# A change to a kernel

A Trainium2 kernel in Tile. Each change is traced through the code before it is run; then its result is given, and at the end why.

## The reference

~~~python
import numpy as np
import jax
import jax.numpy as jnp
def _softmax(x, axis=-1):
    return jax.nn.softmax(x, axis=axis)
def _gelu(x):
    return jax.nn.gelu(x, approximate=True)
def _silu(x):
    return jax.nn.silu(x)
def _sigmoid(x):
    return jax.nn.sigmoid(x)
def _layernorm(x, axis=-1, eps=1e-05):
    m = jnp.mean(x, axis=axis, keepdims=True)
    v = jnp.var(x, axis=axis, keepdims=True)
    return (x - m) / jnp.sqrt(v + eps)
def _scatter_add(tgt, idx, src, axis=0):
    return tgt.at[idx].add(src)
def _segment_sum(src, seg, n):
    return jax.ops.segment_sum(src, seg, n)
kernel_name = 'mk_cond_resid_d1_seqx_r4_d36b50'
def setup_inputs(seed: int=0):
    np.random.seed(seed)
    _w = jnp.asarray
    def _rec_inputs():
        import jax
        import jax.numpy as jnp
        _rk = jax.random.key(seed)
        x = -0.0005207 + 1.001 * jax.random.normal(jax.random.fold_in(_rk, 1), (8, 512, 256), jnp.float32)
        _lenS = 512 - jax.random.randint(jax.random.fold_in(_rk, 7), (8,), 0, max(1, 512 // 4) + 1, jnp.int32)
        _lenS2 = 512 - jax.random.randint(jax.random.fold_in(_rk, 8), (8,), 0, max(1, 512 // 4) + 1, jnp.int32)
        fside_Bx8_0 = jax.random.uniform(jax.random.fold_in(_rk, 11), (8, 8), jnp.float32, 0.0, 0.556406)
        condB_sharedgateprob = jax.random.uniform(jax.random.fold_in(_rk, 12), (8,), jnp.float32, 0.0, 0.794948)
        return (x, fside_Bx8_0, condB_sharedgateprob)
    x, fside_Bx8_0, condB_sharedgateprob = _rec_inputs()
    def _L0_cond_setup():
        import jax, jax.numpy as jnp
        import numpy as np
        E, B, S, D, F = (8, 2, 256, 256, 1024)
        key = jax.random.key(seed)
        ks = jax.random.split(key, 9)
        sc_d = 1.0 / np.sqrt(D)
        sc_f = 1.0 / np.sqrt(F)
        hidden_states = jax.random.normal(ks[0], (B, S, D), dtype=jnp.float32)
        gating_probs = jax.nn.softmax(jax.random.normal(ks[1], (B, E), dtype=jnp.float32), axis=-1)
        shared_gate_prob = jax.nn.sigmoid(jax.random.normal(ks[2], (B, 1), dtype=jnp.float32))
        Wg = jax.random.normal(ks[3], (E, D, F), dtype=jnp.float32) * sc_d
        Wu = jax.random.normal(ks[4], (E, D, F), dtype=jnp.float32) * sc_d
        Wd = jax.random.normal(ks[5], (E, F, D), dtype=jnp.float32) * sc_f
        Sg = jax.random.normal(ks[6], (D, F), dtype=jnp.float32) * sc_d
        Su = jax.random.normal(ks[7], (D, F), dtype=jnp.float32) * sc_d
        Sd = jax.random.normal(ks[8], (F, D), dtype=jnp.float32) * sc_f
        return {'hidden_states': hidden_states, 'gating_probs': gating_probs, 'shared_gate_prob': shared_gate_prob, 'Wg': Wg, 'Wu': Wu, 'Wd': Wd, 'Sg': Sg, 'Su': Su, 'Sd': Sd}
    _L0_cond_all = _L0_cond_setup()
    _L0_cond_in = {k: v for k, v in _L0_cond_all.items() if k in ('Wg', 'Wu', 'Wd', 'Sg', 'Su', 'Sd')}
    del _L0_cond_all
    return {'x': x, 'fside_Bx8_0': fside_Bx8_0, 'condB_sharedgateprob': condB_sharedgateprob, 'L0_cond_Wg': _L0_cond_in['Wg'], 'L0_cond_Wu': _L0_cond_in['Wu'], 'L0_cond_Wd': _L0_cond_in['Wd'], 'L0_cond_Sg': _L0_cond_in['Sg'], 'L0_cond_Su': _L0_cond_in['Su'], 'L0_cond_Sd': _L0_cond_in['Sd']}
def reference(x, fside_Bx8_0, condB_sharedgateprob, L0_cond_Wg, L0_cond_Wu, L0_cond_Wd, L0_cond_Sg, L0_cond_Su, L0_cond_Sd):
    import jax
    import jax.numpy as jnp
    def _L0_cond_ref(hidden_states, gating_probs, shared_gate_prob, Wg, Wu, Wd, Sg, Su, Sd):
        import jax, jax.numpy as jnp
        import numpy as np
        E, B, S, D, F = (8, 2, 256, 256, 1024)
        h = hidden_states
        g = jnp.einsum('bsd,edf->ebsf', h, Wg)
        u = jnp.einsum('bsd,edf->ebsf', h, Wu)
        expert_outs = jnp.einsum('ebsf,efd->ebsd', jax.nn.silu(g) * u, Wd)
        expert_output = jnp.einsum('be,ebsd->bsd', gating_probs, expert_outs)
        shared = jnp.einsum('bsf,fd->bsd', jax.nn.silu(h @ Sg) * (h @ Su), Sd)
        sg = shared_gate_prob[:, :, None]
        return (1.0 - sg) * expert_output + sg * shared
    x = x + _L0_cond_ref(x, fside_Bx8_0, condB_sharedgateprob[:, None], L0_cond_Wg, L0_cond_Wu, L0_cond_Wd, L0_cond_Sg, L0_cond_Su, L0_cond_Sd)
    return x
~~~

## The kernel

This version passes the check below. Lines that stand in the diff are not repeated here, as marked.

~~~python
from contextlib import ExitStack
import concourse.bass as bass
import concourse.tile as tile
from concourse import mybir
from concourse.bass import ts
from concourse.masks import make_identity
from concourse._compat import with_exitstack
F32 = mybir.dt.float32
AF = mybir.ActivationFunctionType
ALU = mybir.AluOpType
PSUM = bass.MemoryType.PSUM
@with_exitstack
def kernel_body(
    ctx: ExitStack,
    tc: tile.TileContext,
    x: bass.AP,
    gates: bass.AP,
    shared_gate: bass.AP,
    Wg: bass.AP,
    Wu: bass.AP,
    Wd: bass.AP,
    Sg: bass.AP,
    Su: bass.AP,
    Sd: bass.AP,
    out: bass.AP,
):
    nc = tc.nc
    B, S, D = x.shape
    E, _, F = Wg.shape
    P = 128
    NT = S // P
    NE = E + 1
    NI = 4
    GRP = F // (NI * P)
# ... lines 35 to 42 stand in the diff
    upool = ctx.enter_context(tc.tile_pool(name="u", bufs=3))
# ... lines 44 to 57 stand in the diff
    )
    ps_g = ctx.enter_context(tc.tile_pool(name="ps_g", bufs=3, space=PSUM))
    ps_o = ctx.enter_context(tc.tile_pool(name="ps_o", bufs=1, space=PSUM))
    ident = const.tile([P, P], F32, name="ident")
    make_identity(nc, ident)
    gp = nc.gpsimd
    ve = nc.vector
    def weights(e):
        return (Wg[e], Wu[e], Wd[e]) if e < E else (Sg, Su, Sd)
    coef = const.tile([P, NE, B], F32, name="coef")
    gt = const.tile([P, B, E], F32, name="gt")
    sgt = const.tile([P, B], F32, name="sgt")
    def load_gates():
        nc.scalar.dma_start(
            gt.rearrange("p b e -> p (b e)"),
            gates.rearrange("b e -> (b e)").partition_broadcast(P),
        )
        nc.scalar.dma_start(sgt, shared_gate.partition_broadcast(P))
    def make_coef():
        rest = const.tile([P, B], F32, name="rest")
        gp.tensor_scalar(rest, sgt, -1.0, 1.0, ALU.mult, ALU.add)
        for e in range(E):
            gp.tensor_tensor(coef[:, e, :], gt[:, :, e], rest, ALU.mult)
        gp.tensor_copy(coef[:, E, :], sgt)
    scratch = {}
    back = {}
    made = []
# ... lines 85 to 92 stand in the diff
    def turn(bank, blocks):
        for t, block in enumerate(blocks):
            nc.tensor.transpose(bank[:, ts(t, P)], block, ident)
    def load_rows(pool, tag, b):
        rows = []
        for c in range(2):
            t = pool.tile([P, 2, D], F32, tag=tag, name=f"xin{b}_{c}")
            nc.sync.dma_start(
                t, x[b].rearrange("(p t) d -> p t d", t=NT)[:, 2 * c : 2 * c + 2, :]
            )
            rows.append(t)
        return rows
    def turn_x(h, pool, tag, loaded=None):
        rows = loaded or [load_rows(pool, tag, NI * h)]
        for i in range(NI):
            xt = xpool.tile([P, 2, S], F32, tag="x", name=f"x{h}_{i}")
            for n_, k in enumerate((0, 1) if CI[i] == 0.0 else (1, 0)):
                pt, n = new_po(f"ptx{h}_{i}_{k}", h > 0)
                turn(pt, [rows[i][t // 2][:, t % 2, ts(k, P)] for t in range(NT)])
                turned[n] = True
                if k == 1:
                    nc.scalar.copy(xt[:, 1], pt)
                elif CI[i] == 0.0:
                    ve.tensor_copy(xt[:, 0], pt)
                else:
                    ve.scalar_tensor_tensor(
                        xt[:, 0], xt[:, 1], -CI[i], pt, ALU.mult, ALU.add
                    )
                if n_ == 1:
                    xhub[h, i] = xt
# ... lines 123 to 128 stand in the diff
        v, b0, b1 = (
# ... lines 130 to 139 stand in the diff
            scratch[h, p] = dram.tile([P, 3, S], F32, tag=f"xs{h}_{p}", name=f"xs{h}_{p}")
            for k, t in enumerate(tiles):
                nc.sync.dma_start(scratch[h, p][:, k], t)
# ... lines 143 to 168 stand in the diff
            u.store.append((scratch[u.h, p], v, b))
        else:
            nc.sync.dma_start(b, scratch[u.h, p][:, 1:3])
        u.VB[p] = b
    def store_forms(u):
        for to, v, b in u.store:
            nc.sync.dma_start(to[:, 0], v)
            nc.sync.dma_start(to[:, 1:3], b)
        u.store = []
    def touch_banks():
        banks = [
            pool.tile([P, S], F32, tag=tag, name=f"touch{tag}{k}")
            for pool, tag, n in ((ps_g, "g0", 3), (ps_g, "g1", 3), (ps_o, "po0", 1), (ps_o, "po1", 1))
            for k in range(n)
        ]
        zero = zpool.tile([P, 2 * S], mybir.dt.bfloat16, tag="z", name="zero")[:, :S]
        ve.memset(zero, 0.0)
        warm = const.tile([P, 1], F32, name="warm")
        nc.scalar.activation(warm, ident[:, 0:1], AF.Silu)
        for bank in banks:
            nc.tensor.matmul(bank, zero[:, 0:P], zero, start=True, stop=True)
    class Unit:
        pass
    units = []
    for h in range(NH):
        for e in range(NE):
            for g in range(GRP):
                u = Unit()
                u.n, u.h, u.e, u.g = len(units), h, e, g
                u.opens = e == 0 and g == 0
                u.closes = e == NE - 1 and g == GRP - 1
# ... lines 200 to 206 stand in the diff
        for m in range(2):
            nc.sync.dma_start(
                t[:, m],
                weights(u.e)[m][:, ts(NI * u.g + i, P)].rearrange(
                    "(k p) f -> p k f", p=P
# ... lines 212 to 284 stand in the diff
        if m == 0:
            s = spool.tile([P, S], F32, tag="sg", name=f"sg{i}{j}_{u.name}")
            nc.scalar.activation(s, bank, AF.Silu)
# ... lines 288 to 295 stand in the diff
            u.h_[i, j] = t
    def P_step(u, i, m):
        bank = new_bank(u, m, f"c{i}{i}")
        u.bank[i, i, m] = bank
# ... lines 300 to 323 stand in the diff
            bank, u.at[i][:, m], xhub[u.h, i][:, 1],
# ... lines 325 to 354 stand in the diff
        )
        other = new_bank(u, m, f"c{i}{j}")
# ... lines 357 to 365 stand in the diff
            bank, u.W[p][:, r, m], u.VB[p][:, r],
            start=False, stop=True, skip_group_check=True,
        )
# ... lines 369 to 446 stand in the diff
        else:
            pt = ps_g.tile([P, S], F32, tag=f"g{r}", name=f"pto{b}_{r}")
        turn(pt, [block[:, ts(t, P)] for t in range(NT)])
        if h + 1 < NH:
            t = iopool.tile([P, S], F32, tag="to", name=f"to{b}_{r}", bufs=1)
            nc.scalar.copy(t, pt)
            gp.tensor_tensor(xr, t.rearrange("p (t d) -> p t d", t=NT), xr, ALU.add)
# ... lines 454 to 460 stand in the diff
        def differences(p):
            x_difference(u, p)
            w_difference(u, p)
        def sums(p):
            x_sums(u, p)
            w_sums(u, p)
        for p, make in ((0, w_difference), (0, w_sums), (1, w_difference), (1, w_sums)):
            make(u, p)
        if u.n:
            make_at(u, 3)
        w_difference(u, 2)
        ahead = ((0, x_difference), (0, x_sums), (1, x_difference), (1, x_sums), (2, x_difference))
        if u.n:
            for p, make in ahead:
                make(u, p)
        for kind, i in (
            ("Q", 0), ("P", 1), ("P", 2), ("Q", 1), ("Q", 2), ("P", 3), ("R", 0), ("Q", 3),
        ):
            if kind == "P" and i == 3:
                seed(u, 0)
            for m in range(2):
                if kind == "Q":
                    Q_step(u, i, m)
                elif kind == "P":
                    P_step(u, i, m)
# ... lines 486 to 491 stand in the diff
        for p in range(len(PAIRS)):
# ... lines 493 to 507 stand in the diff
                seed(u, p + 1)
            for m in range(2):
                if not last:
                    R1_step(u, p + 1, m)
# ... lines 512 to 534 stand in the diff
        tc.manual_schedule(engines=HAND | {mybir.EngineType.Activation})
    )
    load_gates()
# ... lines 538 to 546 stand in the diff
        P_step(units[0], 0, m)
    make_coef()
    for i in range(NI):
        make_at(units[0], i)
    behind, acc = iter(()), {}
    for u in units:
        final = u.closes
        nxt = units[u.n + 1] if u.n + 1 < len(units) else None
        g = gate_up(u, nxt)
# ... lines 556 to 572 stand in the diff
                    if nG >= 18 and nG % 3 == 0:
                        next(turning, None)
                    if nG in (33, 39, 45):
# ... lines 576 to 594 stand in the diff
            by_hand.close()
# ... lines 596 to 616 stand in the diff
    "fside_Bx8_0",
    "condB_sharedgateprob",
    "L0_cond_Wg",
    "L0_cond_Wu",
    "L0_cond_Wd",
    "L0_cond_Sg",
    "L0_cond_Su",
    "L0_cond_Sd",
]
_OUTS = [((8, 512, 256), "float32")]
def kernel(**inputs):
    import numpy as _np
    import concourse.bacc as _bacc
    import concourse.tile as _tile
    from concourse import mybir as _mybir
    from concourse.bass_utils import run_bass_kernel_spmd as _run
    nc = _bacc.Bacc("TRN2", target_bir_lowering=False, num_devices=1)
    arrays, args = {}, []
    for name in _INS:
        a = _np.ascontiguousarray(inputs[name])
        arrays[f"in_{name}_dram"] = a
        args.append(nc.dram_tensor(f"in_{name}_dram", a.shape, _mybir.dt.from_np(a.dtype), kind="ExternalInput").ap())
    for i, (shape, dtype) in enumerate(_OUTS):
        dt = _mybir.dt.from_np(_np.dtype(dtype))
        args.append(nc.dram_tensor(f"out_{i}_dram", shape, dt, kind="ExternalOutput").ap())
    with _tile.TileContext(nc) as tc:
        kernel_body(tc, *args)
    r = _run(nc, [arrays], core_ids=[0])
    got = tuple(r.results[0][f"out_{i}_dram"] for i in range(len(_OUTS)))
    return got[0]
~~~

## The check

Each version is built for the chip and then run in the instruction-level simulator with its race detector on. The run must end, and the outputs must be finite and agree with the reference within bounds. A version can fail by a data race, a semaphore race, a deadlock, NaN or inf, wrong values, a read of memory that it has not written, or a refusal by the build. The simulator fills memory that was never written with NaN and refuses most reads of bytes that still belong to an earlier tile. Tile gives a tile its slot at its first write; tiles of one tag take their slots in the order in which the code first writes them, while other ready work may be reordered; a deadlock over slots is found when the kernel is built.

## Change 1, to the kernel above

~~~diff
--- before.py
+++ after.py
@@ -35,8 +35,7 @@
     NH = B // NI
     CI = (0.0, 1.0, -1.0, 2.0)
     PAIRS = ((1, 0), (0, 2), (3, 0), (1, 2), (3, 1), (3, 2))
-    FBANK = 3
-    PLAIN = ()
+    OWN = (0, 1, 2, 3, 4, 5)
     const = ctx.enter_context(tc.tile_pool(name="const", bufs=1))
     wpool = ctx.enter_context(tc.tile_pool(name="w", bufs=5))
     atpool = ctx.enter_context(tc.tile_pool(name="at", bufs=3))
@@ -44,14 +43,15 @@
     xpool = ctx.enter_context(tc.tile_pool(name="xp", bufs=4))
     vpool = ctx.enter_context(tc.tile_pool(name="v", bufs=3))
     bpool = ctx.enter_context(tc.tile_pool(name="b", bufs=2))
-    ppool = ctx.enter_context(tc.tile_pool(name="p", bufs=16))
-    hapool = ctx.enter_context(tc.tile_pool(name="ha", bufs=10))
-    hbpool = ctx.enter_context(tc.tile_pool(name="hb", bufs=13))
-    tpool = ctx.enter_context(tc.tile_pool(name="t", bufs=6))
+    ppool = ctx.enter_context(tc.tile_pool(name="p", bufs=6))
+    ddpool = ctx.enter_context(tc.tile_pool(name="dd", bufs=8))
+    hpool = ctx.enter_context(tc.tile_pool(name="h", bufs=12))
+    sumpool = ctx.enter_context(tc.tile_pool(name="sum", bufs=8))
+    tpool = ctx.enter_context(tc.tile_pool(name="t", bufs=2))
     apool = ctx.enter_context(tc.tile_pool(name="ap", bufs=1))
     zpool = ctx.enter_context(tc.tile_pool(name="z", bufs=6))
     spool = ctx.enter_context(tc.tile_pool(name="s", bufs=4))
-    dpool = ctx.enter_context(tc.tile_pool(name="d", bufs=3))
+    dpool = ctx.enter_context(tc.tile_pool(name="d", bufs=2))
     iopool = ctx.enter_context(tc.tile_pool(name="io", bufs=2))
     dram = ctx.enter_context(
         tc.tile_pool(name="dram", bufs=1, space=bass.MemoryType.DRAM)
@@ -85,8 +85,11 @@
     xhub = {}
     turned = [False, False]
     po_next = [0]
+    held = [False, False]
     def new_po(name, turns=False):
         k = po_next[0]
+        if held[k]:
+            k = 1 - k
         if not turns:
             po_next[0] = 1 - k
         return ps_o.tile([P, S], F32, tag=f"po{k}", name=name), k
@@ -123,6 +126,11 @@
                     if len(rows) < NI:
                         rows.append(load_rows(pool, tag, NI * h + i + 1))
                 yield
+    def add_scaled(eng, out_, v, d, B):
+        if d == 1.0:
+            eng.tensor_tensor(out_, v, B, ALU.add)
+        else:
+            ve.scalar_tensor_tensor(out_, B, d, v, ALU.mult, ALU.add)
     def make_forms(h, p):
         i, j = PAIRS[p]
         d = CI[i] - CI[j]
@@ -130,10 +138,8 @@
             zpool.tile([P, S], F32, tag="z", name=f"f{k}{h}_{p}") for k in range(3)
         )
         ve.tensor_sub(v, xhub[h, i][:, 0], xhub[h, j][:, 0])
-        if d != 1.0:
-            nc.scalar.mul(v, v, 1.0 / d)
-        ve.tensor_add(b0, v, xhub[h, j][:, 1])
-        gp.tensor_tensor(b1, v, xhub[h, i][:, 1], ALU.add)
+        add_scaled(ve, b0, v, d, xhub[h, j][:, 1])
+        add_scaled(gp, b1, v, d, xhub[h, i][:, 1])
         made.append((h, p, (v, b0, b1)))
     def store_made():
         for h, p, tiles in made:
@@ -143,26 +149,20 @@
         made.clear()
     def x_difference(u, p):
         i, j = PAIRS[p]
-        if plain(u, p):
-            return
         v = vpool.tile([P, S], F32, tag="v", name=f"v{u.name}_{p}")
         if (u.h, p) not in scratch:
-            d = CI[i] - CI[j]
             ve.tensor_sub(v, xhub[u.h, i][:, 0], xhub[u.h, j][:, 0])
-            if d != 1.0:
-                nc.scalar.mul(v, v, 1.0 / d)
         else:
             nc.sync.dma_start(v, scratch[u.h, p][:, 0])
         u.V[p] = v
     def x_sums(u, p):
         i, j = PAIRS[p]
-        if plain(u, p):
-            return
+        d = CI[i] - CI[j]
         v = u.V[p]
         b = bpool.tile([P, 2, S], F32, tag="b", name=f"b{u.name}_{p}")
         if (u.h, p) not in scratch:
-            ve.tensor_add(b[:, 0], v, xhub[u.h, j][:, 1])
-            gp.tensor_tensor(b[:, 1], v, xhub[u.h, i][:, 1], ALU.add)
+            add_scaled(ve, b[:, 0], v, d, xhub[u.h, j][:, 1])
+            add_scaled(gp, b[:, 1], v, d, xhub[u.h, i][:, 1])
             scratch[u.h, p] = dram.tile(
                 [P, 3, S], F32, tag=f"xs{u.h}_{p}", name=f"xs{u.h}_{p}"
             )
@@ -200,7 +200,9 @@
                 u.name = f"{h}_{e}_{g}"
                 u.raw, u.at, u.U, u.W, u.V, u.VB = {}, {}, {}, {}, {}, {}
                 u.Ps, u.Ds, u.f, u.bank, u.h_ = {}, {}, {}, {}, {}
-                u.wd, u.T, u.sg, u.store = {}, {}, {}, []
+                u.sg, u.rows, u.cols, u.X, u.store = {}, {}, {}, {}, []
+                u.sums = []
+                u.ad, u.Ud, u.Wd = {}, {}, {}
                 units.append(u)
     def load_w(u, i):
         t = wpool.tile([P, 2, 2, P], F32, tag="w", name=f"w{u.name}_{i}")
@@ -212,73 +214,63 @@
                 ),
             )
         u.raw[i] = t
-    def scaled_sum(out_, s, a, b, sub):
-        if s in (1.0, -1.0):
-            if s == 1.0:
-                gp.tensor_tensor(out_, a, b, ALU.subtract if sub else ALU.add)
-            else:
-                assert not sub
-                gp.tensor_tensor(out_, b, a, ALU.subtract)
-        else:
-            nc.scalar.mul(out_, a, s)
-            gp.tensor_tensor(out_, out_, b, ALU.subtract if sub else ALU.add)
     def make_at(u, i):
         raw = u.raw[i]
         if CI[i] == 0.0:
             u.at[i] = raw[:, :, 1]
             return
         t = atpool.tile([P, 2, P], F32, tag="at", name=f"at{u.name}_{i}")
-        if CI[i] == 2.0 and (u.opens or units[u.n - 1].opens):
-            gp.tensor_tensor(t, raw[:, :, 0], raw[:, :, 1], ALU.add)
-            gp.tensor_tensor(t, t, raw[:, :, 0], ALU.add)
-            u.at[i] = t
-            return
-        scaled_sum(t, CI[i], raw[:, :, 0], raw[:, :, 1], False)
+        at_of(t, CI[i], raw[:, :, 0], raw[:, :, 1])
         u.at[i] = t
-    def plain(u, p):
-        return u.n == 0 and p in PLAIN
+    def at_of(t, c, a, A):
+        if c == -1.0:
+            gp.tensor_tensor(t, A, a, ALU.subtract)
+        else:
+            gp.tensor_tensor(t, a, A, ALU.add)
+            if c == 2.0:
+                gp.tensor_tensor(t, t, a, ALU.add)
+    def difference(U, p, at):
+        i, j = PAIRS[p]
+        d = CI[i] - CI[j]
+        gp.tensor_tensor(U, at[i], at[j], ALU.subtract)
+        if d != 1.0:
+            nc.scalar.mul(U, U, 1.0 / d)
     def w_difference(u, p):
-        i, j = PAIRS[p]
-        if plain(u, p):
-            return
         U = upool.tile([P, 2, P], F32, tag="u", name=f"u{u.name}_{p}")
-        gp.tensor_tensor(U, u.at[i], u.at[j], ALU.subtract)
+        difference(U, p, u.at)
         u.U[p] = U
     def w_sums(u, p):
         i, j = PAIRS[p]
-        d = CI[i] - CI[j]
-        if plain(u, p):
-            u.W[p] = []
-            for r, (k, c) in enumerate(((i, CI[j]), (j, CI[i]))):
-                a, A = u.raw[k][:, :, 0], u.raw[k][:, :, 1]
-                if c != 0.0:
-                    t = upool.tile([P, 2, P], F32, tag="u", name=f"m{u.name}_{p}_{r}")
-                    scaled_sum(t, c, a, A, False)
-                    A = t
-                u.W[p].append(A)
-            return
         W = bpool.tile([P, 2, 2, P], F32, tag="wb", name=f"wb{u.name}_{p}")
-        scaled_sum(W[:, 0], -d, u.raw[i][:, :, 0], u.U[p], False)
-        scaled_sum(W[:, 1], d, u.raw[j][:, :, 0], u.U[p], True)
+        gp.tensor_tensor(W[:, 0], u.U[p], u.raw[i][:, :, 0], ALU.subtract)
+        gp.tensor_tensor(W[:, 1], u.raw[j][:, :, 0], u.U[p], ALU.subtract)
         u.W[p] = W
-    def load_d(u, pairs):
-        for I in pairs:
-            t = dpool.tile([P, 2, D], F32, tag="wd", name=f"wd{u.name}_{I}")
-            r0 = (NI * u.g + 2 * I) * P
-            nc.sync.dma_start(
-                t,
-                weights(u.e)[2][r0 : r0 + 2 * P].rearrange("(c p) d -> p c d", p=P),
-            )
-            s = dpool.tile([P, 4, P], F32, tag="sd", name=f"sd{u.name}_{I}")
-            a11, a21 = t[:, 0, 0:P], t[:, 0, P : 2 * P]
-            a12, a22 = t[:, 1, 0:P], t[:, 1, P : 2 * P]
-            gp.tensor_tensor(s[:, 0], a21, a22, ALU.add)
-            gp.tensor_tensor(s[:, 1], s[:, 0], a11, ALU.subtract)
-            gp.tensor_tensor(s[:, 2], a11, a21, ALU.subtract)
-            gp.tensor_tensor(s[:, 3], a12, s[:, 1], ALU.subtract)
-            u.wd[I] = {
-                1: a11, 2: a12, 3: s[:, 3], 4: a22, 5: s[:, 0], 6: s[:, 1], 7: s[:, 2]
-            }
+    def load_d(u):
+        t = dpool.tile([P, NI, D], F32, tag="wd", name=f"wd{u.name}")
+        r0 = NI * u.g * P
+        nc.sync.dma_start(
+            t, weights(u.e)[2][r0 : r0 + NI * P].rearrange("(c p) d -> p c d", p=P)
+        )
+        u.raw_d = t
+    def make_ad(u):
+        t = dpool.tile([P, NI, P], F32, tag="ad", name=f"ad{u.name}")
+        for i in range(NI):
+            a, A = u.raw_d[:, i, 0:P], u.raw_d[:, i, P : 2 * P]
+            if CI[i] != 0.0:
+                at_of(t[:, i], CI[i], a, A)
+                A = t[:, i]
+            u.ad[i] = A
+    def d_forms(u, p):
+        lo, hi = sorted(PAIRS[p])
+        U = upool.tile([P, P], F32, tag="ud", name=f"ud{u.name}_{p}")
+        difference(U, p, u.ad)
+        W = upool.tile([P, 2, P], F32, tag="wd", name=f"wd{u.name}_{p}")
+        gp.tensor_tensor(
+            W, U.unsqueeze(1).to_broadcast([P, 2, P]),
+            u.raw_d[:, lo : hi + 1 : hi - lo, 0:P], ALU.subtract,
+        )
+        u.Ud[p] = U
+        u.Wd[p] = {lo: W[:, 0], hi: W[:, 1]}
     def new_bank(u, m, name):
         return ps_g.tile([P, S], F32, tag=f"g{m}", name=f"{name}{m}_{u.name}")
     def finish(u, m, i, j, bank):
@@ -288,8 +280,7 @@
             u.sg[i, j] = s
         else:
             b = NI * u.h + j
-            pool, tag = (hapool, "ha") if j < 2 else (hbpool, "hb")
-            t = pool.tile([P, S], F32, tag=tag, name=f"h{i}{j}_{u.name}")
+            t = hpool.tile([P, S], F32, tag="h", name=f"h{i}{j}_{u.name}")
             ve.scalar_tensor_tensor(
                 t, u.sg[i, j], coef[:, u.e, b : b + 1], bank, ALU.mult, ALU.mult
             )
@@ -300,24 +291,21 @@
         nc.tensor.matmul(
             bank, u.raw[i][:, m, 0], xhub[u.h, i][:, 0], start=True, stop=True
         )
-        t = ppool.tile([P, S], F32, tag="p", name=f"P{i}{m}_{u.name}")
-        nc.scalar.copy(t, bank)
-        u.Ps[i, m] = t
-        for p in range(FBANK):
-            if max(PAIRS[p]) == i:
-                make_f(u, p, m, bank)
-    def make_f(u, p, m, bank=None):
-        if plain(u, p) or (p, m) in u.f:
-            return
-        i, j = PAIRS[p]
-        f = zpool.tile([P, S], F32, tag="z", name=f"f{i}{j}{m}_{u.name}")
-        if bank is None:
-            gp.tensor_tensor(f, u.Ps[j, m], u.Ps[i, m], ALU.subtract)
-        elif i > j:
-            ve.tensor_sub(f, u.Ps[j, m], bank)
-        else:
-            ve.tensor_sub(f, bank, u.Ps[i, m])
-        u.f[p, m] = f
+        if i < 3:
+            t = ppool.tile([P, S], F32, tag="p", name=f"P{i}{m}_{u.name}")
+            nc.scalar.copy(t, bank)
+            u.Ps[i, m] = t
+        for p, (k, j) in enumerate(PAIRS):
+            if max(k, j) == i:
+                o = u.Ps[min(k, j), m]
+                t = o
+                if i < 3:
+                    t = zpool.tile([P, S], F32, tag="z", name=f"f{k}{j}{m}_{u.name}")
+                if k == i:
+                    ve.tensor_sub(t, o, bank)
+                else:
+                    ve.tensor_sub(t, bank, o)
+                u.f[p, m] = t
     def Q_step(u, i, m):
         bank = u.bank[i, i, m]
         nc.tensor.matmul(
@@ -325,30 +313,16 @@
             start=False, stop=True, skip_group_check=True,
         )
         finish(u, m, i, i, bank)
-        t = ppool.tile([P, S], F32, tag="p", name=f"D{i}{m}_{u.name}")
+        t = ddpool.tile([P, S], F32, tag="dd", name=f"D{i}{m}_{u.name}")
         nc.scalar.copy(t, bank)
         u.Ds[i, m] = t
-    def plain_step(u, p, m, r, k):
-        i, j = PAIRS[p] if r == 0 else PAIRS[p][::-1]
-        if k == 0:
-            u.bank[i, j, m] = new_bank(u, m, f"c{i}{j}")
-        nc.tensor.matmul(
-            u.bank[i, j, m], u.W[p][r][:, m] if k else u.raw[i][:, m, 0],
-            xhub[u.h, j][:, k], start=k == 0, stop=k == 1,
-        )
-        if k:
-            finish(u, m, i, j, u.bank[i, j, m])
     def seed(u, p):
         i, j = PAIRS[p]
-        for m in range(2 if not plain(u, p) else 0):
+        for m in range(2):
             u.bank[j, i, m] = new_bank(u, m, f"c{j}{i}")
             nc.scalar.copy(u.bank[j, i, m], u.f[p, m])
     def R1_step(u, p, m):
         i, j = PAIRS[p]
-        if plain(u, p):
-            for k in range(2):
-                plain_step(u, p, m, 0, k)
-            return
         bank = u.bank[j, i, m]
         nc.tensor.matmul(
             bank, u.U[p][:, m], u.V[p], start=False, stop=True, skip_group_check=True
@@ -357,9 +331,6 @@
         u.bank[i, j, m] = other
         ve.tensor_sub(other, u.Ds[j, m], bank)
     def R_step(u, p, m, r):
-        if plain(u, p):
-            plain_step(u, p, m, 1, r)
-            return
         i, j = PAIRS[p] if r == 0 else PAIRS[p][::-1]
         bank = u.bank[i, j, m]
         nc.tensor.matmul(
@@ -369,78 +340,132 @@
         if r == 1:
             ve.tensor_add(bank, bank, u.Ds[j, m])
         finish(u, m, i, j, bank)
-    def T_sums(u, J, x):
-        for I in range(2):
-            h = {(r, c): u.h_.get((2 * I + r, 2 * J + c)) for r in range(2) for c in range(2)}
-            a, b = {
-                5: (h[0, 1], h[0, 0]), 6: (h[1, 1], u.T.get((J, I, 5))),
-                7: (h[1, 1], h[0, 1]), 4: (h[1, 0], u.T.get((J, I, 6))),
-            }[x]
-            t = tpool.tile([P, S], F32, tag="t", name=f"T{x}_{I}{J}_{u.name}")
-            eng = ve if I == 1 and u.n + 1 == len(units) else gp
-            eng.tensor_tensor(t, a, b, ALU.subtract)
-            u.T[J, I, x] = t
-    def down(u, acc, last):
-        for J in range(2):
-            for n, x in enumerate((1, 5, 2, 6, 3, 7, 4) if last else (1, 5, 3, 2, 6, 7, 4)):
-                ahead = (6, None, 7, 4)[n] if n < 4 else None
-                if ahead:
-                    T_sums(u, J, ahead)
-                if n == 4 and J == 0:
-                    T_sums(u, 1, 5)
-                po, k = new_po(f"po{x}_{J}_{u.name}")
-                opens = (J, x) not in acc
-                seeded = not opens and not turned[k]
-                turned[k] = False
-                if seeded:
-                    nc.scalar.copy(po, acc[J, x])
-                for I in range(2):
-                    b = {
-                        1: u.h_[2 * I, 2 * J], 2: u.h_[2 * I + 1, 2 * J],
-                        3: u.h_[2 * I + 1, 2 * J + 1],
-                    }.get(x)
-                    if b is None:
-                        b = u.T[J, I, x]
-                    first = not seeded and I == 0
-                    nc.tensor.matmul(
-                        po, u.wd[I][x], b,
-                        start=first, stop=True, skip_group_check=not first,
-                    )
-                    if I == 1:
-                        if opens:
-                            acc[J, x] = apool.tile(
-                                [P, S], F32, tag=f"acc{J}{x}", name=f"acc{J}{x}_{u.h}"
-                            )
-                        other = {2: 1, 6: 1, 3: 1, 7: 6, 4: 7}.get(x) if last else None
-                        if not opens and not seeded:
-                            ve.tensor_add(acc[J, x], po, acc[J, x])
-                            if other:
-                                ve.tensor_add(acc[J, x], acc[J, x], acc[J, other])
-                        elif other is None:
-                            nc.scalar.copy(acc[J, x], po)
-                        else:
-                            ve.tensor_add(acc[J, x], po, acc[J, other])
-                        if last and x == 6:
-                            ve.tensor_add(acc[J, 1], acc[J, 6], acc[J, 5])
-                        if last and x == 7:
-                            ve.tensor_add(acc[J, 5], acc[J, 7], acc[J, 5])
-                    yield
-                if last and x in (2, 3, 7, 4):
-                    r, c, i = {2: (0, 0, 2), 3: (0, 1, 3), 7: (1, 1, 5), 4: (1, 0, 4)}[x]
-                    ends.append((u.h, J, r, c, acc[J, i]))
-    BACK = [(J, r, c) for J in range(2) for r, c in ((0, 0), (0, 1), (1, 1), (1, 0))]
+    def h_sums(u, p):
+        i, j = PAIRS[p]
+        u.X[p] = tpool.tile([P, S], F32, tag="t", name=f"X{p}_{u.name}")
+        ve.tensor_sub(u.X[p], u.h_[j, i], u.h_[i, j])
+        for k, l in ((i, j), (j, i)):
+            for which, n in (("rows", k), ("cols", l)):
+                u.sums.append((which, n, (k, l)))
+    def add_sum(u):
+        which, n, at = u.sums.pop(0)
+        sums = getattr(u, which)
+        first = n not in sums
+        if first:
+            sums[n] = sumpool.tile([P, S], F32, tag="sum", name=f"{which}{n}_{u.name}")
+        gp.tensor_tensor(sums[n], u.h_[n, n] if first else sums[n], u.h_[at], ALU.add)
+    def flush_sums(u, which, n):
+        while any(w == which and k == n for w, k, _ in u.sums):
+            add_sum(u)
+    combos = []
+    def down(u, acc):
+        def tile_of(key):
+            acc[key] = apool.tile(
+                [P, S], F32, tag=f"acc{key[0]}{key[1]}", name=f"acc{key[0]}{key[1]}_{u.h}"
+            )
+            return acc[key]
+        def put(key, bank, s):
+            if key not in acc:
+                if s == 1.0:
+                    nc.scalar.copy(tile_of(key), bank)
+                else:
+                    nc.scalar.mul(tile_of(key), bank, s)
+            elif s == 1.0:
+                ve.tensor_add(acc[key], bank, acc[key])
+            elif s == -1.0:
+                ve.tensor_sub(acc[key], acc[key], bank)
+            else:
+                ve.scalar_tensor_tensor(acc[key], bank, s, acc[key], ALU.mult, ALU.add)
+        def carried(key, w, b):
+            po, k = new_po(f"{key[0]}{key[1]}_{u.name}")
+            seeded = key in acc and not turned[k]
+            turned[k] = False
+            if seeded:
+                nc.scalar.copy(po, acc[key])
+            nc.tensor.matmul(
+                po, w, b, start=not seeded, stop=True, skip_group_check=seeded
+            )
+            if seeded:
+                nc.scalar.copy(acc[key], po)
+            else:
+                put(key, po, 1.0)
+        def single(key, w, b):
+            po, k = new_po(f"{key[0]}{key[1]}_{u.name}")
+            turned[k] = False
+            nc.tensor.matmul(po, w, b, start=True, stop=True)
+            return po, k
+        def pair(p):
+            i, j = PAIRS[p]
+            d = CI[i] - CI[j]
+            A, k = single(("r", p), u.Wd[p][i], u.h_[i, j])
+            put(("B", j), A, d)
+            held[k] = True
+            yield
+            if p in OWN:
+                carried(("S", p), u.Wd[p][j], u.h_[j, i])
+            else:
+                o, _ = single(("s", p), u.Wd[p][j], u.h_[j, i])
+                put(("B", i), o, -d)
+                put(("V", p), o, -1.0)
+            yield
+            nc.tensor.matmul(
+                A, u.Ud[p], u.X[p], start=False, stop=True, skip_group_check=True
+            )
+            put(("V", p), A, 1.0)
+            held[k] = False
+            po_next[0] = 1 - k
+            if u.closes:
+                V, b = acc["V", p], (acc["b", i], acc["b", j])
+                if p in OWN:
+                    combos.append((V, -1.0, acc["S", p]))
+                    combos.append((acc["B", i], -d, acc["S", p]))
+                combos.append((b[0], 1.0, V))
+                combos.append((b[1], -1.0, V))
+            yield
+        def ends_of(i):
+            if CI[i] != 0.0:
+                combos.append((acc["B", i], -CI[i], acc["b", i]))
+            combos.append((u.h, i, acc))
+        for p in range(5):
+            yield from pair(p)
+        for what in ("p0", "q0", "p1", "q1", 5, "q2", "p2", "q3", "p3"):
+            if what == 5:
+                yield from pair(5)
+                continue
+            i = int(what[1])
+            if what[0] == "p":
+                flush_sums(u, "rows", i)
+                carried(("b", i), u.raw_d[:, i, 0:P], u.rows[i])
+            else:
+                flush_sums(u, "cols", i)
+                po, _ = single(("q", i), u.ad[i], u.cols[i])
+                put(("B", i), po, 1.0)
+            if u.closes and what in ("q0", "q1", "p2", "p3"):
+                ends_of(i)
+            yield
+    def combine():
+        to, s, what = combos.pop(0)
+        if not isinstance(s, float):
+            h, i, acc = to, s, what
+            for r in (0, 1):
+                ends[h, i, r] = acc["bB"[r], i]
+        elif s in (1.0, -1.0):
+            ve.tensor_tensor(to, to, what, ALU.add if s > 0 else ALU.subtract)
+        else:
+            ve.scalar_tensor_tensor(to, what, s, to, ALU.mult, ALU.add)
+    BACK = [(0, 1), (0, 0), (1, 1), (2, 1), (1, 0), (2, 0), (3, 1), (3, 0)]
     def block_of(a, b, r):
         return a[b].rearrange("(p t) d -> p t d", t=NT)[:, :, ts(r, P)]
-    def load_back(h, J, r, c, pool=None, tag="io"):
-        if (h, J, r, c) not in back:
-            b = NI * h + 2 * J + c
-            xr = (pool or iopool).tile([P, NT, P], F32, tag=tag, name=f"xr{b}_{r}")
-            nc.sync.dma_start(xr, block_of(x, b, r))
-            back[h, J, r, c] = xr
-        return back[h, J, r, c]
-    def turn_back(h, J, r, c, block):
-        b = NI * h + 2 * J + c
-        xr = load_back(h, J, r, c)
+    def load_back(h, i, r, pool=None, tag="io"):
+        if (h, i, r) not in back:
+            xr = (pool or iopool).tile([P, NT, P], F32, tag=tag, name=f"xr{h}_{i}_{r}")
+            nc.sync.dma_start(xr, block_of(x, NI * h + i, r))
+            back[h, i, r] = xr
+        return back[h, i, r]
+    def turn_back(h, i, r):
+        b = NI * h + i
+        block = ends.pop((h, i, r))
+        xr = load_back(h, i, r)
         if h + 1 < NH:
             pt, n = new_po(f"pto{b}_{r}", True)
             turned[n] = True
@@ -454,7 +479,7 @@
         else:
             ve.tensor_add(xr, pt.rearrange("p (t d) -> p t d", t=NT), xr)
         nc.sync.dma_start(block_of(out, b, r), xr)
-        n = BACK.index((J, r, c)) + 1
+        n = BACK.index((i, r)) + 1
         if h + 1 < NH and n < len(BACK):
             load_back(h, *BACK[n])
     def gate_up(u, nxt):
@@ -486,6 +511,8 @@
                     if u.n == 0 and m == 1 and i in (1, 3):
                         for p, make in ahead[:2] if i == 1 else ahead[2:]:
                             make(u, p)
+                    if m == 1 and i == 3:
+                        make_ad(u)
                 else:
                     R1_step(u, 0, m)
                 yield
@@ -493,15 +520,13 @@
             last = p + 1 == len(PAIRS)
             if p + 3 < len(PAIRS):
                 differences(p + 3)
+            d_forms(u, p)
             if nxt is not None:
                 if p >= 2:
                     load_w(nxt, p - 2)
                     if p < 5:
                         make_at(nxt, p - 2)
             store_forms(u)
-            if u.n == 0 and p == 4:
-                for q in PLAIN:
-                    make_forms(0, q)
             if p == 5:
                 store_made()
             if not last:
@@ -512,23 +537,21 @@
                 elif nxt is not None:
                     P_step(nxt, 0, m)
                 yield
-                if p + 2 < len(PAIRS):
-                    make_f(u, p + 2, m)
                 for r in range(2):
                     R_step(u, p, m, r)
-                    if p == 5 and m == 0 and r == 1:
-                        T_sums(u, 0, 5)
-                        load_d(u, (0,))
-                    if m == 1 and r == 1 and p + 2 < len(PAIRS):
-                        sums(p + 2)
+                    if m == 1 and r == 1:
+                        h_sums(u, p)
+                        if p + 2 < len(PAIRS):
+                            sums(p + 2)
                     yield
-    HUB = "GGDGGDGGGGDGGGGDGGDDGGDD"
-    BLOCKS = ("GDGGDGGGD", "GDGGDGGGD", "GDGGDGDGGD", "GDGGDGGGD", "GDGGDGGGD", "GDGGDGDGGD")
-    ORDER = HUB + "".join(BLOCKS)
-    FIRST = "DGGDGGDGG" + "G" * 46
-    ends = []
-    since_close = 0
-    BACK_AT = [7 + 5 * k for k in range(8)]
+    HUB = "GGD" * 8
+    BLOCK = "GGDGGDGGD"
+    ORDER = HUB + BLOCK * 6
+    FIRST = "TGGTGGTGG" + "G" * 16 + BLOCK * 5
+    TAKE = 22
+    ends = {}
+    since_close = 100
+    BACK_AT = (5, 7, 9, 13, 15, 18, 21, 24)
     HAND = {mybir.EngineType.PE, mybir.EngineType.Pool}
     by_hand = ExitStack()
     by_hand.enter_context(
@@ -538,9 +561,9 @@
     touch_banks()
     loaded = []
     for i in range(NI):
-        loaded.append(load_rows(tpool, "t", i))
+        loaded.append(load_rows(hpool, "h", i))
         load_w(units[0], i)
-    turning = turn_x(0, tpool, "t", loaded)
+    turning = turn_x(0, hpool, "h", loaded)
     for _ in range(2):
         next(turning)
     for m in range(2):
@@ -556,17 +579,14 @@
         nG = 0
         for what in ORDER if u.n else FIRST:
             if what == "G":
-                if nG == 4 and u.n:
+                if nG == 2:
+                    load_d(u)
+                if nG == TAKE:
                     for _ in behind:
                         pass
-                    pv = units[u.n - 1]
-                    load_d(pv, (1,))
-                    if pv.opens:
+                    if u.opens:
                         acc = {}
-                    behind = down(pv, acc, pv.closes)
-                    if pv.closes:
-                        load_back(pv.h, *BACK[0])
-                        since_close = 0
+                    behind = down(u, acc)
                 if final and nxt is not None:
                     if nG == 18:
                         turning = turn_x(u.h + 1, iopool, "io")
@@ -576,19 +596,24 @@
                         make_forms(u.h + 1, (nG - 33) // 6)
                     if nG in (39, 45, 51):
                         store_made()
+                if nG > TAKE and nG % 2 == 0 and len(u.sums) > 0:
+                    add_sum(u)
+                if nG < TAKE and u.n and units[u.n - 1].sums:
+                    add_sum(units[u.n - 1])
                 next(g)
                 nG += 1
-                if nxt is None and nG in (18, 24, 30, 36, 42):
-                    next(behind, None)
-            elif u.n == 0:
+            elif what == "T":
                 for _ in range(2):
                     next(turning, None)
             else:
+                next(behind, None)
                 since_close += 1
-                if ends and since_close >= BACK_AT[0]:
-                    BACK_AT.pop(0)
-                    turn_back(*ends.pop(0))
-                next(behind, None)
+                if combos:
+                    combine()
+                if u.opens and u.h and since_close == 100:
+                    since_close = 1
+                if since_close in BACK_AT:
+                    turn_back(u.h - 1, *BACK[BACK_AT.index(since_close)])
         for _ in g:
             pass
         if u.n == 0:
@@ -596,21 +621,13 @@
             by_hand.enter_context(tc.manual_schedule(engines=HAND))
         for _ in turning:
             pass
-    for _ in behind:
-        pass
-    pv = units[-1]
-    load_d(pv, (1,))
-    step, due = 0, []
     for n, at in enumerate(BACK):
         load_back(NH - 1, *at, *((zpool, "z") if n < 6 else (iopool, "io")))
-    for _ in down(pv, acc, True):
-        step += 1
-        if due and due[0] < step:
-            due.pop(0)
-            turn_back(*ends.pop(0))
-        due += [step + 1] * (len(ends) - len(due))
-    for end in ends:
-        turn_back(*end)
+    for _ in behind:
+        while combos:
+            combine()
+    for i, r in ((0, 0), (0, 1), (1, 0), (1, 1), (2, 0), (2, 1), (3, 0), (3, 1)):
+        turn_back(NH - 1, i, r)
     by_hand.close()
 _INS = [
     "x",
~~~

### Trace

1. Hunks in order.
- Constants: `FBANK`/`PLAIN` go, `OWN` comes.
- Pools: p 16→6; new dd 8, h 12, sum 8; t 2; d 2; ha and hb go.
- `held` enters `new_po` (tags po0, po1).
- `add_scaled` replaces the 1/d scaling in `make_forms`, `x_difference`, `x_sums`.
- `at_of`, `difference`, `w_sums` are reworked; `load_d`, `make_ad`, `d_forms` add tags wd, ad, ud.
- `finish` writes tag h; `P_step` makes f, partly in place; D goes to tag dd.
- `h_sums`, `add_sum`, `combine` are new; `down` and `BACK` are rewritten; `ends` becomes a dict.
- The driver gets new ORDER, FIRST, TAKE, BACK_AT, `since_close = 100`, and a new tail.

2. SBUF space, bytes per partition:
- const 512+288+256+32+32+32=1152; w 10240; at 3072; u 3072+1536+3072=7680; xp 16384
- v 6144; b 8192+4096=12288; p 12288; dd 16384; h 24576; sum 16384; t 4096
- ap 20 tags (b, B four each; V, S six each) 40960; z 12288; s 8192; d 8192+4096=12288; io 4096+2048=6144

The sum is 210560. The Trainium skill's SBUF page gives about 208 KiB usable. It fits by about 2,300. PSUM is 6+2 banks.

3. Operand legality. `add_scaled(gp, ...)` with d≠1 runs on `ve`. The `gp` calls in `at_of`, `difference`, `d_forms` and `add_sum` take SBUF tiles only, so no Pool operand lies in PSUM. The slice `lo : hi + 1 : hi - lo` gives columns 0,3 for (3,0) and 1,2 for (1,2): two each, matching W.

4. Is f right when written in place? For i=2, p1 and p3 read Ps0 and Ps1 into z tiles. At i=3, p2, p4, p5 overwrite Ps0, Ps1, Ps2, whose other readers came earlier. The value is Ps[j]-Ps[k] in both branches, as before. `nxt` P0 needs two of the six p slots at p=5; Ps0 was released by `seed(u, 2)`. z holds p0, p1, p3, six tiles. The eight dd slots suffice, since Ds0 is last used at p2, before the next Q0.

5. Step counts. gate_up yields 16+6·6=52. ORDER has 16+36 G, FIRST 6+16+30=52. `down` yields 6·3+8=26. After TAKE=22 a unit has 15 D, and the next unit has 8+3=11 before its own TAKE; 26 in all. The last unit leaves 11 for the tail.

6. Slots of X, t with two buffers. X0 is written in G22, X1 in G28, X2 in G34. pair(0) finishes at the D after G28, so X2 has a slot. X5 (G52) needs X3, read after G46. X1 of the next unit (G28) needs X5, read by pair(5) after G14. No circular wait arises. ud and wd, three slots: `d_forms(u,3)` at G35 needs pair(0), done.

7. h with 12 slots. Diagonals come at G2, 8, 10, 16, the others in pairs at 21+6p, 22+6p. `add_sum` runs at 24, 26, ..., 50, fourteen of 24 entries, then ten more at next-unit counts 0 to 9. Live tiles peak at around eight. Eight tiles of x rows in unit 0 are consumed by the transposes of `turn_x`. Eight sums: the last is read at D11 of the next unit, before the next entry at nG=24.

8. Held bank. pair takes bank k, `held[k] = True`; `new_po` then returns 1-k. The later `start=False` matmul onto A finds the bits set by its own `start=True` and no intervening write. By the PSUM page of the Trainium skill, it accumulates. The read by `put(("B", j), A, d)` is ordered with it by Tile.

9. combos at the end of h=0 (unit 17). 31 entries, one per D from D3 on. By D26, 24 are popped; seven remain for D27 to D33, when unit 18's `down` runs. At D30 new B2 is first written, and the combine of old B2 follows in code. Does that lock? The writer of new B2 is a scalar copy that waits for old B2; the combine on Vector needs only old data already produced. No cycle shows.

10. When is h=0 turned back? The only calls in the loop are under `if since_close in BACK_AT`, largest entry 24. The counter starts at `since_close = 100`. Each D runs `since_close += 1` first, then tests `if u.opens and u.h and since_close == 100`. Unit 0 has 15 D: 101, 102, ..., 115. Units 1 to 17 add 26 each, 442, giving 557. Unit 18 (h=1, opens) begins with 558. The test needs 100 after an increment, but the first value tested is 101 and the counter only rises. The old resetting line `since_close = 0` is deleted, and the printed driver holds no other assignment. So the reset to 1 never fires and `since_close in BACK_AT` is never true.

11. Follow it to the output. `NH = 8 // 4 = 2`. `turn_back` is the only writer of `out`, through `nc.sync.dma_start(block_of(out, b, r), xr)`. The tail calls it with `NH - 1` alone, i.e. b=4..7. `ends[0, i, r]` is filled by `combine` but never popped. Hence out[0:4], half the result, is never stored. No instruction reads those bytes, so nothing is refused during the run.

12. Does a Python error come first? `ends.pop` is reached only in the tail. There `while combos: combine()` follows every yield, the last included, so `ends[1, i, r]` exists for all eight calls. Six z tiles and two io tiles hold the xr blocks; their earlier users are finished.

13. Weighing. Space, slots and banks close, with the B2 overlap of step 9 the least comfortable. The missing store of step 11 is certain on every schedule. Memory never written is NaN in the simulator, so the forecast is non-finite values in batches 0 to 3 of the output; should that buffer start as zeros, the same fault would show as wrong values.

Verdict before the run: it produces NaN or inf (chance of passing: 4 in 100).

### Result

The version produced NaN or inf.

~~~text
output 0 (8, 512, 256): relative error nan (under 2e-2 is asked for); farthest at (0, 0, 0): nan for -2.841632843017578; 524288 of 1048576 elements are not finite
~~~

## Trying a fix

Steps 10 and 11 found it: `since_close` never equals 100 at its test, so batches 0 to 3 are never stored. The message's 524288 non-finite elements are exactly 4·512·256, and (0, 0, 0) lies among them. A repair must start the count once, timed against the accumulators.

~~~diff
--- before.py
+++ after.py
@@ -611,5 +611,5 @@
                 if combos:
                     combine()
-                if u.opens and u.h and since_close == 100:
+                if u.opens and u.h and nG == 8:
                     since_close = 1
                 if since_close in BACK_AT:
~~~

Count 1 falls on D19 of step 9's numbering. Count 5 meets `ends[0, 0, 1]` at D23, just filled; count 13 meets `ends[0, 2, 1]` at D31, just filled and before D32's matmul, which needs the bank that new B2's copy reads. One D earlier gives a missing key, one later a slot cycle. All eight blocks go out by D42. The B2 overlap remains the main risk, though the order closes on paper. Chance of passing: 80 in 100.

The patched version passed the check.

The run confirms that all eight blocks of the first half are now stored correctly and that the build closes over old and new B2; the patched version was not run on a chip. The patch cures the fault and keeps the rest of the change. It gives up counting from unit 18's first D and ties the start to `HUB`. Draining `combos` faster could allow an earlier start. The forecast's claims for one D earlier or later were not run.

## Why change 1 failed

Plain Python control flow decides the case: an equality guard on a rising counter fires only if the counter holds exactly that value at a test where the guard's other terms are also true. Before the change, the closing unit's hand-over ran `since_close = 0`, and `if ends and since_close >= BACK_AT[0]` took finished blocks only, in order. A chip would be harmed too: half the output keeps whatever memory held.

The trace in hindsight. The verdict was right, by the real cause; steps 10 and 11 decided it. Recounted and holding: 210560 bytes, 52 G, 26 D, 31 combos, 24 popped by D26, 558.

Step 10 is false in one phrase: "the first value tested is 101". `u.opens and u.h` short-circuits through all of h=0, so the first value compared is 558; the conclusion stands.

Steps 10 and 11 rest on the printed driver, and the exact half agrees with them. Step 9 saw the seven late combos but did not set them against `BACK_AT`: with a reset at unit 18's first D, count 5 would fall on D20, while `ends[0, 0, 1]` is filled at D23. Step 9's doubt over a deadlock is settled by the patched version, which was built and ran with the transposes of old B2 in place; the failing version had no such reader.

To carry over. When a change replaces a counter's reset with an equality test after an increment, run the counter from its start value through the trips where the guard's other terms hold, see whether it has the tested value on one of them, and check that every output block's only store is reached. Then check that the queue feeding those stores is drained by the scheduled counts, and that on each engine whose order `manual_schedule` fixes each store's reads come before the work that waits, directly or through another engine, for the same slot.
